# A change to a kernel

A Trainium2 kernel in raw Bass. Each change is traced through the code before it is run; then its result is given, and at the end why.

## The inputs

From the reference program:

~~~python
kernel_name = 'mk_xattn_seq_d4_seqx_r4_6a656a'
~~~

The reference program's inputs, by name, type and shape:

~~~text
x: float32 [16, 256, 256]
ctx_1024: float32 [16, 120, 256]
itok_BxS_0_255: int32 [16, 256]
mask_BxS2_bf1: bool [16, 120]
L0_xattn_Wq: float32 [256, 256]
L0_xattn_Wk: float32 [256, 256]
L0_xattn_Wv: float32 [256, 256]
L0_xattn_Wo: float32 [256, 256]
L0_xattn_g_q: float32 [256]
L0_xattn_g_c: float32 [256]
L0_xattn_g_out: float32 [256]
L1_xattn_gamma_q: float32 [256]
L1_xattn_gamma_kv: float32 [256]
L1_xattn_Wq: float32 [256, 256]
L1_xattn_Wk: float32 [256, 256]
L1_xattn_Wv: float32 [256, 256]
L1_xattn_Wo: float32 [256, 256]
L2_xattn_w_qkv: float32 [768, 256]
L2_xattn_w_sa_out: float32 [256, 256]
L2_xattn_g1: float32 [256]
L2_xattn_b1: float32 [256]
L2_xattn_wq: float32 [256, 256]
L2_xattn_wk: float32 [256, 256]
L2_xattn_wv: float32 [256, 256]
L2_xattn_w_ca_out: float32 [256, 256]
L2_xattn_g2: float32 [256]
L2_xattn_b2: float32 [256]
L2_xattn_w_ff1: float32 [1024, 256]
L2_xattn_b_ff1: float32 [1024]
L2_xattn_w_ff2: float32 [256, 1024]
L2_xattn_b_ff2: float32 [256]
L2_xattn_g3: float32 [256]
L2_xattn_b3: float32 [256]
L3_xattn_W_Q: float32 [256, 1024]
L3_xattn_W_K: float32 [256, 1024]
L3_xattn_W_V: float32 [256, 1024]
L3_xattn_W_O: float32 [1024, 256]
~~~

## The kernel

This version passes the check below. Parts that the changes do not touch are left out, as marked.

~~~python
from contextlib import ExitStack
import concourse.bass as bass
from concourse import mybir
F32 = mybir.dt.float32
BF16 = mybir.dt.bfloat16
U8 = mybir.dt.uint8
I32 = mybir.dt.int32
ALU = mybir.AluOpType
ACT = mybir.ActivationFunctionType
AX = mybir.AxisListType
B, T, D, C, H = 16, 256, 256, 120, 16
P = 128
KT_ = D // P
HD = D // H
F = 1024
# ... lines 16 to 18 left out
RING = 4
BIG = float(2 ** 100)
EPS_OF = [1e-6, 1e-6, 1.1920929e-07, 1.1920929e-07, 1e-5, 1e-5]
DEN0, DEN1 = 1e-30, 1e-6
# ... lines 23 to 30 stand in the diff
    "km": (0, 0, 0.0), "S": (0, 1, 0.85), "E": (0, 0, 0.0), "N": (0, 0, 0.0), "T": (1, 0, 0.55), "PV": (0, 1, 0.6),
    "OTT": (0, 1, 0.3), "ONT": (1, 0, 0.55), "OUT": (0, 1, 1.8), "outnorm": (0, 0, 0.2),
    "ckv": (2, 0, 1.9), "cout": (0, 0, 0.0), "cin": (0, 0, 0.0), "ckT": (0, 1, 0.3),
# ... lines 34 to 74 left out
def sequence_steps():
    s = [("load", "0", 0), ("masks", "0", 0), ("cnorm", "0", 0), ("xnorm", "0", 0), ("cT", "0", 0), ("k", "0", 0),
         ("xT", "0", 0), ("v", "0", 0), ("q", "0", 0)]
    s += attention("0")
    s += [("outnorm", "0", 0), ("k", "1", 0), ("v", "1", 0), ("xnorm", "1", 0), ("ckv", "C", 0), ("cout", "C", 0),
          ("xT", "1", 0), ("q", "1", 0)]
    s += attention("1")
    s += [("cin", "C", 0), ("xT", "S", 0), ("qkv", "S", 0), ("sout", "S", 0), ("sin", "S", 0), ("qpT", "S", 0),
          ("kpT", "S", 0)]
    s += attention("S")
    s += [("ln", "S", 0), ("ckT", "C", 0), ("xT", "C", 0), ("qc", "C", 0), ("qout", "C", 0), ("qin", "C", 0),
          ("qpT", "C", 0)]
    s += attention("C")
    s += [("ln", "C", 0), ("k3", "3", 0), ("v3", "3", 0), ("xT", "F", 0), ("f1", "F", 0), ("f2", "F", 0), ("ln", "F", 0),
          ("xT", "3", 0), ("q3", "3", 0)]
    s += attention("3")
# ... lines 91 to 113 stand in the diff
            return stack.enter_context(nc.sbuf_tensor(name, shape, dt))
        def two(name, shape, dt=F32):
            return [sb(f"{name}{s}", shape, dt) for s in range(2)]
        def sem(name):
            return stack.enter_context(nc.semaphore(name))
        def sem2(name):
            return [sem(f"{name}{s}") for s in range(2)]
        W = sb("W", [P, WCOLS])
        COLS = sb("COLS", [P, 16])
        ROW = sb("ROW", [P, len(ROWS), D])
        ID = sb("ID", [P, P])
        IDB = sb("IDB", [P, P], BF16)
# ... lines 126 to 132 stand in the diff
        KEY = sb("KEY", [P, 1])
        KEYI = sb("KEYI", [P, 1], I32)
        X = two("X", [P, 2, D])
# ... lines 136 to 138 left out
        KT = two("KT", [P, M3, C])
# ... lines 140 to 156 left out
        VAR = two("VAR", [P, 2])
        BN = two("BN", [P, 2, 6])
        MV = two("MV", [P, 2, 2])
        IDX = two("IDX", [C, T], I32)
# ... lines 161 to 171 stand in the diff
        loaded = sem2("loaded")
        masks_ready = sem2("masks_ready")
        square_done = sem2("square_done")
        rstd_ready = sem2("rstd_ready")
        cn_ready = sem2("cn_ready")
        xn_ready = sem2("xn_ready")
        km_ready = sem2("km_ready")
        exp_done = sem2("exp_done")
        recip_ready = sem2("recip_ready")
        p_scaled = sem2("p_scaled")
        moments = sem2("moments")
        x_ready = sem2("x_ready")
        yb_ready = sem2("yb_ready")
        bounced_out = sem2("bounced_out")
# ... lines 186 to 194 stand in the diff
            at += w
        def weight(name, width):
# ... lines 197 to 213 left out
        def pv(s, block):
            return VS[s] if block == "S" else VA[s]
        def by_position(s, t, n):
# ... lines 217 to 243 stand in the diff
                        sp.dma_start(MCOL[s][:, :], mask[bass.ds(n, 1), :].rearrange("a n -> n a")).then_inc(loaded[s], 16)
                        sp.dma_start(X[s][:, :, :], x[bass.ds(n, 1)].rearrange("a (t p) c -> p (a t) c", p=P))\
# ... lines 246 to 268 stand in the diff
                                             by_position(s, t, T)[k * P:(k + 1) * P]).then_inc(self_in[s], 16)
                        for k in range(2):
# ... lines 271 to 293 stand in the diff
            gp.iota(KEYI[:, :], pattern=[[0, 1]], base=0, channel_multiplier=-1).then_inc(pool, 1)
            gp.wait_ge(pool, 5)
            gp.affine_select(out=ID[:, :], in_=ID[:, :], compare_op=ALU.not_equal, fill=1.0, base=0,
                             pattern=[[-1, P]], channel_multiplier=1).then_inc(pool, 1)
            gp.affine_select(out=CAUSAL[:, :], in_=CAUSAL[:, :], compare_op=ALU.is_ge, fill=-BIG, base=0,
                             pattern=[[-1, P]], channel_multiplier=1).then_inc(consts, 1)
# ... lines 300 to 303 left out
            gp.wait_ge(pool, 8)
            gp.affine_select(out=HM[:, :], in_=HM[:, :], compare_op=ALU.is_gt, fill=0.0, base=HD,
                             pattern=[[HD, 8]], channel_multiplier=-1).then_inc(consts, 1)
            gp.affine_select(out=HM3[:, :], in_=HM3[:, :], compare_op=ALU.is_gt, fill=0.0, base=D3,
                             pattern=[[D3, 2]], channel_multiplier=-1).then_inc(consts, 1)
            gp.tensor_copy(IDB[:, :], ID[:, :]).then_inc(consts, 1)
            gp.tensor_copy(KEY[:, :], KEYI[:, :]).then_inc(consts, 1)
# ... lines 311 to 360 stand in the diff
                            src = KT[s][:, 2 * i:2 * i + 2, None, :].to_broadcast([P, 2, 2, n])
                            sel = HM3[:, None, :, None].to_broadcast([P, 2, 2, n])
                        else:
                            dst = KM[s][:, i % 2, 0:4 * n].rearrange("p (h n) -> p h n", h=4)
                            src = kt(s, blk)[:, i // 2:i // 2 + 1, :].to_broadcast([P, 4, n])
# ... lines 366 to 391 stand in the diff
                        for t in range(2):
# ... lines 393 to 403 stand in the diff
                    if st.name == "cT":
                        b = bank(a).rearrange("p (j n) -> p j n", n=P)
# ... lines 406 to 408 left out
                        ins.then_inc(a_empty, 1)
# ... lines 410 to 412 left out
                        ins.then_inc(a_empty, 1)
                    if st.name == "xT":
                        b = bank(a).rearrange("p (k n) -> p k n", n=T)
                        if blk in "01":
# ... lines 417 to 419 left out
                            ins.then_inc(a_empty, 1)
                        else:
                            act.activation(XT[s][:, :, :], b, ACT.Copy).then_inc(a_empty, 1)
                    if st.name == "q" or st.name == "qpT":
                        b = bank(a).rearrange("p (k n) -> p k n", n=T)
                        act.activation(QT[s][:, :, :], b, ACT.Copy).then_inc(a_empty, 1)
                    if st.name == "ONT":
                        b = bank(a).rearrange("p (k n) -> p k n", n=T)
                        act.activation(XT[s][:, :, :], b, ACT.Copy).then_inc(a_empty, 1)
# ... lines 429 to 435 stand in the diff
                            act.activation(VA[s][0:C, :, HD], ONEF[0:C, :], ACT.Copy)
                            act.activation(VA[s][0:C, :, 0:HD], b, ACT.Copy).then_inc(a_empty, 1)
                    if st.name == "v3":
                        for j in range(2):
                            b = bank(a + j)
                            act.activation(V3[s][0:C, j, :], b[0:C, :], ACT.Copy).then_inc(a_empty, 1)
                    if st.name == "ckv":
                        for t in range(2):
                            b = bank(a + t)[0:C, 0:D]
                            act.activation(CN[s][:, t, :], b, ACT.Copy).then_inc(a_empty, 1)
# ... lines 446 to 455 left out
                    if st.name == "f1":
                        for j in range(4):
# ... lines 458 to 462 left out
                            ins.then_inc(a_empty, 1)
                    if st.name == "q3":
                        for j in range(4):
                            b = bank(a + j)
                            act.activation(WIDE[s][:, j * 512:(j + 1) * 512], b, ACT.Copy).then_inc(a_empty, 1)
                    if st.name == "PV3":
                        b = bank(a)
# ... lines 470 to 476 stand in the diff
                            dst = PT[s][0:C, g % 2, 2 * half:2 * half + 2, 0:2, :].rearrange("p h q n -> p h (q n)")
                            act.activation(dst, PB[s][0:C, i % RING, :].rearrange("p (h n) -> p h n", h=2), ACT.Square,
                                           scale=0.25).then_inc(exp_done[s], 1)
                        else:
                            act.activation(p, p, ACT.Exp, scale=0.125 if blk == "3" else 0.25).then_inc(exp_done[s], 1)
                    if st.name == "T":
# ... lines 483 to 485 left out
                        if blk == "S" and qt == 1:
                            dst = PT[s][:, g % 2, 2 * half:2 * half + 2, 1:3, :].rearrange("p h t n -> p h (t n)")
                            act.activation(dst, b.rearrange("p (h n) -> p h n", h=2), ACT.Copy).then_inc(a_empty, 1)
                        else:
                            act.activation(PT[s][0:n, g % 2, :, qt, :], b.rearrange("p (h n) -> p h n", h=4), ACT.Copy)\
# ... lines 491 to 534 stand in the diff
                        dve.tensor_scalar(BAND[s][:, :], BAND[s][:, :], 1.0, None, ALU.is_le).then_inc(masks_ready[s], 1)
                    if st.name == "k" or st.name == "ckT":
                        b = bank(d).rearrange("p (k n) -> p k n", n=T)[:, :, 0:C]
                        dve.tensor_copy(KT[s][:, 0:2, :], b).then_inc(d_empty, 1)
                    if st.name == "kpT":
                        b = bank(d).rearrange("p (k n) -> p k n", n=T)
                        dve.tensor_copy(kt(s, "S"), b).then_inc(d_empty, 1)
                    if st.name == "k3":
                        for j in range(2):
                            b = bank(d + j)[:, 0:4 * C].rearrange("p (m n) -> p m n", m=4)
                            dve.tensor_copy(KT[s][:, 4 * j:4 * j + 4, :], b).then_inc(d_empty, 1)
                    if st.name == "S":
# ... lines 547 to 553 stand in the diff
                                    scalar=0.0, in1=BAND[s][:, :], op0=ALU.max, op1=ALU.mult)
                            ins.then_inc(d_empty, 1)
                        else:
# ... lines 557 to 560 left out
                            own(dve.tensor_reduce(NM[s][:, i % RING, 0:nh], b, AX.X, ALU.max, negate=True))
                            dve.tensor_tensor(PB[s][:, i % RING, 0:nh * n].rearrange("p (h n) -> p h n", h=nh), b,
# ... lines 563 to 569 stand in the diff
                    if st.name == "PV":
                        b = bank(d)[:, 0:T]
                        dve.tensor_copy(OT[s][:, i % 2, :], b).then_inc(d_empty, 1)
                    if st.name == "OTT":
# ... lines 574 to 577 left out
                        dve.tensor_tensor(XN[s][:, :, i * 64:(i + 1) * 64].rearrange("p t (h c) -> p t h c", h=4),
                                          b[:, :, :, 0:HD], REC[s][:, i, :, :, None].to_broadcast([P, 2, 4, HD]),
                                          ALU.mult).then_inc(d_empty, 1)
                    if st.name in ("OUT", "OUT3"):
# ... lines 582 to 608 stand in the diff
                                                        RSTD[s][:, t:t + 1], ALU.subtract, ALU.mult)
                            ins.then_inc(x_ready[s], 1)
                        else:
# ... lines 612 to 616 left out
                            for t in range(2):
                                ins = dve.scalar_tensor_tensor(out=X[s][:, t, :], in0=X[s][:, t, :],
# ... lines 619 to 636 stand in the diff
                def bank_d(d, *data):
                    pe.wait_ge(d_empty, it * ND + max([d + 1, *data]))
                    return PD[:, d % RING, :]
                def after_a(*counts):
                    pe.wait_ge(a_empty, it * NA + max(counts))
                def after_d(count):
                    pe.wait_ge(d_empty, it * ND + count)
                def product(out, lhs, rhs):
# ... lines 645 to 654 stand in the diff
                            ins = pe.transpose(b[:, j * P:j * P + C], src, ID[0:C, 0:C])
# ... lines 656 to 658 left out
                            ins = pe.transpose(b[:, j * P:j * P + C], CN[s][:, 1, j * P:(j + 1) * P], ID[0:C, 0:C])
# ... lines 660 to 673 stand in the diff
                                ins = pe.transpose(b[:, k * T + t * P:k * T + (t + 1) * P], src[:, t, k * P:(k + 1) * P], ID[:, :])
                        ins.then_inc(a_full, 1)
                    if st.name == "k":
# ... lines 677 to 682 left out
                        ins.then_inc(d_full, 1)
# ... lines 684 to 699 left out
                    if st.name == "qkv":
                        for t in range(2):
                            b = bank_a(a + t, by_a("xT", blk, 0, s))
                            product(b, [XT[s][:, k, t * P:(t + 1) * P] for k in range(2)],
                                    [WQKV[:, k, 0:2 * D] for k in range(2)]).then_inc(a_full, 1)
# ... lines 705 to 714 left out
                        ins.then_inc(a_full, 1)
# ... lines 716 to 731 stand in the diff
                        ins.then_inc(d_full, 1)
                    if st.name == "S":
                        g, qt, half = units(blk)[i]
                        if i == 0:
                            if blk == "3":
                                after_a(by_a("q3", "3", 0, s, 4))
# ... lines 738 to 753 stand in the diff
                                ins = pe.matmul(b[0:C, j * T:(j + 1) * T], KM[s][:, g % 2, h * C:(h + 1) * C],
# ... lines 755 to 760 left out
                        else:
# ... lines 762 to 767 left out
                            else:
                                pe.matmul(b.rearrange("p (h n) -> p h n", h=2), q, k[:, 2 * half:2 * half + 2, :],
                                          start=True, stop=False)
                                ins = pe.matmul(b.rearrange("p (h n) -> p h n", h=2)[:, :, P:T], IDB[:, :],
                                                CAUSAL[:, None, :].to_broadcast([P, 2, P]), start=False, stop=True)
                        ins.then_inc(d_full, 1)
# ... lines 774 to 782 stand in the diff
                            ins = pe.transpose(b[0:n, j * P:(j + 1) * P], PB[s][:, i % RING, j * n:(j + 1) * n], ID[:, :])
# ... lines 784 to 790 stand in the diff
                        if blk == "3":
# ... lines 792 to 840 left out
                    if st.name == "f2" or st.name == "OUT3":
# ... lines 842 to 851 left out
                        ins.then_inc(d_full, 1)
                    if st.name == "k3":
                        for j in range(2):
# ... lines 855 to 859 left out
                            ins.then_inc(d_full, 1)
                    if st.name == "v3":
                        for j in range(2):
# ... lines 863 to 870 stand in the diff
    from concourse.bass_utils import run_bass_kernel_spmd as run
# ... lines 872 to 881 left out
    wall = np.ascontiguousarray(np.concatenate([tiles(w) for w in parts], axis=1))
    cols = np.ascontiguousarray(np.concatenate(
        [v[n].reshape(-1, P).T for n in (L0 + "g_q", L0 + "g_c", L1 + "gamma_q", L1 + "gamma_kv", L2 + "b_ff1")], axis=1))
    rows = np.stack([v[n] for n in (L0 + "g_out", L2 + "g1", L2 + "b1", L2 + "g2", L2 + "b2", L2 + "b_ff2", L2 + "g3",
# ... lines 886 to 896 left out
~~~

## The check

Each version is built for the chip and then run in the instruction-level simulator with its race detector on. The run must end, and the outputs must be finite and agree with the reference within bounds. A version can fail by a data race, a semaphore race, a deadlock, NaN or inf, wrong values, a read of memory that it has not written, or a refusal by the build. The simulator fills memory that was never written with NaN and refuses most reads of bytes that still belong to an earlier tile.

## Change 1, to the kernel above

~~~diff
--- before.py
+++ after.py
@@ -23,8 +23,10 @@
 WIDTHS = [("q0", 512), ("k0", 512), ("v0", 512), ("o0", 512), ("q1", 512), ("k1", 512), ("v1", 512), ("o1", 512),
           ("qkv", 1536), ("so", 512), ("qc", 512), ("kvc", 1024), ("co", 512), ("f1", 2048), ("f2", 2048),
           ("Q3", 2048), ("K3", 2048), ("V3", 2048), ("O3", 2048)]
+BLOCK_WIDTHS = [("0", 2048), ("1", 2048), ("S", 2048), ("C", 2048), ("F", 4096), ("3", 8192)]
 WCOLS = sum(w for _, w in WIDTHS)
 ROWS = ["g_out", "g1", "b1", "g2", "b2", "b_ff2", "g3", "b3"]
+SPLIT_AT = ("ln", "S", 0)
 COST = {
     "load": (0, 0, 0.0), "masks": (0, 0, 0.0), "cnorm": (0, 0, 0.0), "cT": (2, 0, 0.9),
     "xnorm": (0, 0, 0.2), "xT": (1, 0, 0.6), "k": (0, 1, 0.9), "v": (1, 0, 0.9), "q": (1, 0, 1.8),
@@ -91,23 +93,54 @@
     s += [("ln", "3", 0), ("store", "3", 0)]
     return s
 class Step:
-    def __init__(self, name, block, i, slot, a, d):
-        self.name, self.block, self.i, self.slot, self.a, self.d = name, block, i, slot, a, d
-def merged_order(lag):
-    seq = sequence_steps()
-    at, clock, order, a, d = [0, 0], [0.0, float(lag)], [], 0, 0
-    while min(at) < len(seq):
-        s = 0 if at[1] == len(seq) or (at[0] < len(seq) and clock[0] <= clock[1]) else 1
-        name, block, i = seq[at[s]]
-        na, nd, cost = COST[name]
-        order.append(Step(name, block, i, s, a, d))
-        a, d = a + na, d + nd
-        clock[s] += cost
+    def __init__(self, name, block, i, slot, back, a, d):
+        self.name, self.block, self.i, self.slot, self.back, self.a, self.d = name, block, i, slot, back, a, d
+SEQUENCE = sequence_steps()
+SPLIT = SEQUENCE.index(SPLIT_AT)
+SECOND_HALF = set(SEQUENCE[SPLIT:])
+NA, ND = 2 * sum(COST[x[0]][0] for x in SEQUENCE), 2 * sum(COST[x[0]][1] for x in SEQUENCE)
+assert NA % RING == 0 and ND % RING == 0
+def merged():
+    lists = [[(x, 0, 0) for x in SEQUENCE], [(x, 1, 1) for x in SEQUENCE[SPLIT:]] + [(x, 1, 0) for x in SEQUENCE[:SPLIT]]]
+    at, clock, order = [0, 0], [0.0, 0.0], []
+    while at != [len(x) for x in lists]:
+        s = 0 if at[1] == len(lists[1]) or (at[0] < len(lists[0]) and clock[0] <= clock[1]) else 1
+        order.append(lists[s][at[s]])
+        clock[s] += COST[lists[s][at[s]][0][0]][2]
         at[s] += 1
-    return order, a, d
-ORDER, NA, ND = merged_order(14.0)
-assert NA % RING == 0 and ND % RING == 0
-FIND = {(x.name, x.block, x.i, x.slot): x for x in ORDER}
+    return order
+def numbered(order, a, d):
+    steps = []
+    for (name, block, i), slot, back in order:
+        steps.append(Step(name, block, i, slot, back, a, d))
+        a, d = a + COST[name][0], d + COST[name][1]
+    return steps, a, d
+FIRST, A1, D1 = numbered([x for x in merged() if not x[2]], 0, 0)
+LOOP, _, _ = numbered(merged(), A1, D1)
+LAST, _, _ = numbered([x for x in merged() if x[2]], A1, D1)
+PASSES = B // 2
+def table(steps):
+    found = {}
+    for x in LOOP:
+        if x.slot == 1 and not x.back:
+            found[x.name, x.block, x.i, 1, 1] = (x.a - NA, x.d - ND)
+    for x in steps:
+        found[x.name, x.block, x.i, x.slot, x.back] = (x.a, x.d)
+    return found
+VEC_OWN = {"masks": 2, "S": 1, "N": 1, "OTT": 2, "ln": 4}
+POOL_OWN = {"cnorm": 1, "xnorm": 1, "outnorm": 1, "ln": 1}
+def own_before(own):
+    before, n = {}, 0
+    for x in SEQUENCE:
+        before[x] = n
+        n += 0 if x[:2] == ("S", "1") else 2 if x[:2] == ("ln", "3") else own.get(x[0], 0)
+    return before, n
+VEC_BEFORE, VEC_N = own_before(VEC_OWN)
+POOL_BEFORE, POOL_N = own_before(POOL_OWN)
+SQUARE_NO = {("cnorm", "0"): 1, ("xnorm", "0"): 2, ("outnorm", "0"): 3, ("xnorm", "1"): 4}
+LN_NO = {"S": 1, "C": 2, "F": 3, "3": 4}
+GROUP_NO = {"0": 0, "1": 4, "S": 8, "C": 12, "3": 16}
+EXP_NO = {"0": 0, "1": 8, "S": 16, "C": 28, "3": 36}
 def build(nc, x, ctx, idx, mask, wall, cols, rows, scratch, out):
     with ExitStack() as stack:
         def sb(name, shape, dt=F32):
@@ -126,7 +159,7 @@
         CAUSAL = sb("CAUSAL", [P, P], BF16)
         HM = sb("HM", [P, 8])
         HM3 = sb("HM3", [P, 2])
-        ONEB = sb("ONEB", [1, P], BF16)
+        TOP = sb("TOP", [P, P], BF16)
         ONEF = sb("ONEF", [P, H])
         NHALF = sb("NHALF", [P, 2])
         EPS = sb("EPS", [P, len(EPS_OF)])
@@ -161,11 +194,12 @@
         BAND = two("BAND", [C, T])
         MROW = two("MROW", [1, C], U8)
         MCOL = two("MCOL", [C, 1], U8)
-        BIAS = two("BIAS", [1, C], BF16)
+        BIAS = two("BIAS", [P, C], BF16)
         MASK = two("MASK", [C, 1])
         PA = stack.enter_context(nc.psum_tensor("PA", [P, RING, 512], F32))
         PD = stack.enter_context(nc.psum_tensor("PD", [P, RING, 512], F32))
-        weights_in = sem("weights_in")
+        weights_in = {blk: sem(f"weights_in_{blk}") for blk, _ in BLOCK_WIDTHS}
+        vectors_in = sem("vectors_in")
         consts = sem("consts")
         a_full, d_full = sem("a_full"), sem("d_full")
         a_empty, d_empty = sem("a_empty"), sem("d_empty")
@@ -186,9 +220,12 @@
         self_in, ckv_in, qc_in = sem2("self_in"), sem2("ckv_in"), sem2("qc_in")
         stored = sem2("stored")
         slot_free = sem2("slot_free")
+        sync_turns = sem("sync_turns")
         stats_done = sem("stats_done")
         vec = sem("vec")
         pool = sem("pool")
+        vec_own = sem2("vec_own")
+        var_ready = sem2("var_ready")
         offsets, at = {}, 0
         for name, w in WIDTHS:
             offsets[name] = (at, w)
@@ -217,27 +254,24 @@
             flat = scratch[s, t].rearrange("n c -> (n c)")[0:n * D]
             return flat.rearrange("(h n d) -> n h d", h=H, d=HD)
         block = stack.enter_context(nc.Block())
-        class Nth:
-            def __init__(self, it):
-                self.it, self.n = it, {}
-            def __call__(self, semaphore, per, unit=1):
-                k = self.n.get(id(semaphore), 0) + 1
-                self.n[id(semaphore)] = k
-                assert k <= per, (semaphore, k, per)
-                return self.it * (per * unit) + k * unit
         N_LOAD, N_KM, N_EXP, N_L3 = 5, 5 * G, 8 * 4 + 12, 8
+        def three_passes(eng, steps_of):
+            steps_of(FIRST, 0, [0, 0], 0)
+            own = [eng.alloc_register(f"pass_of_slot{s}") for s in range(2)]
+            with eng.Fori(0, PASSES - 1) as it:
+                for r in own:
+                    eng.reg_mov(r, it)
+                steps_of(LOOP, it, [eng.snap(r) for r in own], 1)
+            steps_of(LAST, PASSES - 1, [PASSES - 1] * 2, 1)
         @block.sync
         def _(sp):
-            for a, b in ((0, 2048), (2048, 4096), (4096, 6144), (6144, 8192), (8192, 12288), (12288, 16384), (16384, WCOLS)):
-                if a == 0:
-                    sp.dma_start(COLS[:, :], cols).then_inc(weights_in, 16)
-                    sp.dma_start(ROW[:, :, :], rows.rearrange("(a r) c -> a r c", a=1).to_broadcast([P, len(ROWS), D]))\
-                      .then_inc(weights_in, 16)
-                sp.dma_start(W[:, a:b], wall[:, a:b]).then_inc(weights_in, 16)
-            with sp.Fori(0, B // 2) as it:
-                nth = Nth(it)
-                for st in ORDER:
-                    s, n = st.slot, it * 2 + st.slot
+            def steps_of(steps, it, turn, before):
+                found = table(steps)
+                def seq(per, k):
+                    return turn[st.slot] * per + (k + (before - st.back) * per)
+                for st in steps:
+                    s = st.slot
+                    n = it * 2 + (s + 2 * (before - st.back))
                     if st.name == "load":
                         sp.dma_start(CX[s][:, :], ctx[bass.ds(n, 1)].rearrange("a n c -> (a n) c")).then_inc(loaded[s], 16)
                         sp.dma_start(MROW[s][:, :], mask[bass.ds(n, 1), :]).then_inc(loaded[s], 16)
@@ -246,23 +280,24 @@
                           .then_inc(loaded[s], 16)
                         sp.dma_start(IDX[s][:, :], idx[bass.ds(n, 1), :].to_broadcast([C, T])).then_inc(loaded[s], 16)
                     if st.name == "cout":
-                        sp.wait_ge(a_empty, it * NA + FIND["ckv", "C", 0, s].a + 2 + RING)
+                        sp.wait_ge(a_empty, it * NA + found["ckv", "C", 0, s, st.back][0] + 2 + RING)
                         for t in range(2):
                             sp.dma_start(scratch[s, 3 + t, 0:C, :], CN[s][:, t, :]).then_inc(bounced_out[s], 16)
                     if st.name == "cin":
-                        sp.wait_ge(d_full, it * ND + FIND["OUT", "1", 0, s].d + 1)
-                        sp.wait_ge(bounced_out[s], it * 96 + 32)
+                        sp.wait_ge(d_full, it * ND + found["OUT", "1", 0, s, st.back][1] + 1)
+                        sp.sem_inc(sync_turns, 1)
+                        sp.wait_ge(bounced_out[s], seq(96, 32))
                         sp.dma_start(KP[s][:, :].rearrange("p (h d) -> p h d", d=HD), by_position(s, 3, C))\
                           .then_inc(ckv_in[s], 16)
                         sp.dma_start(VA[s][0:C, :, 0:HD], by_position(s, 4, C)).then_inc(ckv_in[s], 16)
                     if st.name == "sout":
-                        sp.wait_ge(a_empty, it * NA + FIND["qkv", "S", 0, s].a + 3 + RING)
+                        sp.wait_ge(a_empty, it * NA + found["qkv", "S", 0, s, st.back][0] + 3 + RING)
                         for t in range(3):
                             src = WIDE[s][:, 0:6 * D].rearrange("p (k t c) -> p k t c", k=2, t=3)[:, :, t, :]
                             sp.dma_start(scratch[s, t].rearrange("(k p) c -> p k c", p=P), src)\
                               .then_inc(bounced_out[s], 16)
                     if st.name == "sin":
-                        sp.wait_ge(bounced_out[s], it * 96 + 80)
+                        sp.wait_ge(bounced_out[s], seq(96, 80))
                         for t, dst in ((0, XT[s]), (1, XN[s])):
                             for k in range(2):
                                 sp.dma_start(dst[:, k, :].rearrange("p (h d) -> p h d", d=HD),
@@ -271,23 +306,26 @@
                             sp.dma_start(VS[s][:, k, :, 0:HD], by_position(s, 2, T)[k * P:(k + 1) * P])\
                               .then_inc(self_in[s], 16)
                     if st.name == "qout":
-                        sp.wait_ge(a_empty, it * NA + FIND["qc", "C", 0, s].a + 1 + RING)
+                        sp.wait_ge(a_empty, it * NA + found["qc", "C", 0, s, st.back][0] + 1 + RING)
                         sp.dma_start(scratch[s, 0].rearrange("(k p) c -> p k c", p=P),
                                      WIDE[s][:, 0:2 * D].rearrange("p (k c) -> p k c", k=2)).then_inc(bounced_out[s], 16)
                     if st.name == "qin":
-                        sp.wait_ge(bounced_out[s], it * 96 + 96)
+                        sp.wait_ge(bounced_out[s], seq(96, 96))
                         for k in range(2):
                             sp.dma_start(XT[s][:, k, :].rearrange("p (h d) -> p h d", d=HD),
                                          by_position(s, 0, T)[k * P:(k + 1) * P]).then_inc(qc_in[s], 16)
                     if st.name == "store":
-                        sp.wait_ge(x_ready[s], it * 5 + 5)
+                        sp.wait_ge(x_ready[s], seq(5, 5))
+                        sp.sem_inc(sync_turns, 1)
                         sp.dma_start(out[bass.ds(n, 1)].rearrange("a (t p) c -> p (a t) c", p=P), XN[s][:, :, :])\
                           .then_inc(stored[s], 16)
-                        sp.wait_ge(stored[s], it * 16 + 16)
+                        sp.wait_ge(stored[s], seq(16, 16))
                         sp.sem_inc(slot_free[s], 1)
+            three_passes(sp, steps_of)
         @block.gpsimd
         def _(gp):
             gp.memset(ID[:, :], 0.0).then_inc(pool, 1)
+            gp.memset(TOP[:, :], 0.0)
             gp.memset(CAUSAL[:, :], 0.0).then_inc(pool, 1)
             gp.memset(HM[:, :], 1.0).then_inc(pool, 1)
             gp.memset(HM3[:, :], 1.0).then_inc(pool, 1)
@@ -311,50 +349,47 @@
             gp.memset(NHALF[:, :], -0.5).then_inc(consts, 1)
             for j, eps in enumerate(EPS_OF):
                 gp.memset(EPS[:, j:j + 1], eps)
-            gp.memset(ONEB[:, :], 1.0).then_inc(consts, 1)
+            gp.memset(TOP[0:1, :], 1.0).then_inc(consts, 1)
             gp.memset(ONEF[:, :], 1.0).then_inc(consts, 1)
             gp.wait_ge(consts, 8)
-            with gp.Fori(0, B // 2) as it:
-                nth = Nth(it)
-                base = 8
-                steps_in_pass = [0]
-                def own(ins):
-                    steps_in_pass[0] += 1
-                    ins.then_inc(pool, 1)
-                    gp.wait_ge(pool, it * POOL_N + base + steps_in_pass[0])
+            def steps_of(steps, it, turn, before):
+                found = table(steps)
+                def seq(per, k):
+                    return turn[st.slot] * per + (k + (before - st.back) * per)
                 def rstd(s, n, src, eps):
                     w = src.shape[-1]
-                    own(gp.tensor_tensor(VAR[s][0:n, 0:w], src, EPS[0:n, eps:eps + w], ALU.add))
+                    gp.tensor_tensor(VAR[s][0:n, 0:w], src, EPS[0:n, eps:eps + w], ALU.add).then_inc(var_ready[s], 1)
+                    gp.wait_ge(var_ready[s], seq(POOL_N, POOL_BEFORE[st.name, st.block, st.i] + 1))
                     gp.tensor_tensor(RSTD[s][0:n, 0:w], VAR[s][0:n, 0:w], NHALF[0:n, 0:w], ALU.pow)\
                       .then_inc(rstd_ready[s], 1)
-                for st in ORDER:
+                for st in steps:
                     s, blk, i = st.slot, st.block, st.i
                     if st.name == "cnorm":
-                        gp.wait_ge(square_done[s], nth(square_done[s], 4))
+                        gp.wait_ge(square_done[s], seq(4, SQUARE_NO[st.name, blk]))
                         rstd(s, C, SS[s][0:C, 0:1].to_broadcast([C, 2]), 1)
                     if st.name == "xnorm":
-                        gp.wait_ge(square_done[s], nth(square_done[s], 4))
+                        gp.wait_ge(square_done[s], seq(4, SQUARE_NO[st.name, blk]))
                         if blk == "0":
-                            gp.wait_ge(cn_ready[s], nth(cn_ready[s], 1))
+                            gp.wait_ge(cn_ready[s], seq(1, 1))
                         rstd(s, P, SS[s][:, 2:4], 0 if blk == "0" else 2)
                     if st.name == "outnorm":
-                        gp.wait_ge(square_done[s], nth(square_done[s], 4))
+                        gp.wait_ge(square_done[s], seq(4, SQUARE_NO[st.name, blk]))
                         rstd(s, P, SS[s][:, 2:4], 0)
                     if st.name == "ln":
-                        gp.wait_ge(moments[s], nth(moments[s], 4))
+                        gp.wait_ge(moments[s], seq(4, LN_NO[blk]))
                         rstd(s, P, MV[s][:, :, 1:2].rearrange("p a b -> p (a b)"), 4)
                         if blk == "C":
-                            gp.wait_ge(x_ready[s], it * 5 + 3)
+                            gp.wait_ge(x_ready[s], seq(5, 3))
                             gp.tensor_tensor(XN[s][:, :, :], X[s][:, :, :],
                                              ROW[:, ROWS.index("b_ff2"):ROWS.index("b_ff2") + 1, :].to_broadcast([P, 2, D]),
                                              ALU.add).then_inc(yb_ready[s], 1)
                     if st.name == "km":
                         if i >= 2:
                             last = max(n for n, u in enumerate(units(blk)) if u[0] == i - 2)
-                            gp.wait_ge(d_full, it * ND + FIND["S", blk, last, s].d + 1)
+                            gp.wait_ge(d_full, it * ND + found["S", blk, last, s, st.back][1] + 1)
                         if i == 0:
-                            src = FIND[{"0": "k", "1": "k", "S": "kpT", "C": "ckT", "3": "k3"}[blk], blk, 0, s]
-                            gp.wait_ge(d_empty, it * ND + src.d + (2 if blk == "3" else 1) + RING)
+                            src = found[{"0": "k", "1": "k", "S": "kpT", "C": "ckT", "3": "k3"}[blk], blk, 0, s, st.back][1]
+                            gp.wait_ge(d_empty, it * ND + src + (2 if blk == "3" else 1) + RING)
                         n = keys(blk)
                         if blk == "3":
                             dst = KM[s][:, i % 2, 0:4 * n].rearrange("p (m h n) -> p m h n", m=2, h=2)
@@ -366,26 +401,36 @@
                             sel = HM[:, (i % 2) * 4:(i % 2) * 4 + 4, None].to_broadcast([P, 4, n])
                         gp.tensor_tensor(dst, src, sel, ALU.mult).then_inc(km_ready[s], 1)
                     if st.name == "N":
-                        gp.wait_ge(recip_ready[s], nth(recip_ready[s], N_L3))
+                        gp.wait_ge(recip_ready[s], seq(N_L3, i + 1))
                         p = PB[s][:, i % RING, 0:4 * C].rearrange("p (h n) -> p h n", h=4)
                         gp.tensor_tensor(p, p, REC[s][:, i % RING, 0, :, None].to_broadcast([P, 4, C]), ALU.mult)\
                           .then_inc(p_scaled[s], 1)
-                assert steps_in_pass[0] == POOL_N, steps_in_pass
+            three_passes(gp, steps_of)
         @block.scalar
         def _(act):
+            act.dma_start(COLS[:, :], cols).then_inc(vectors_in, 16)
+            at = 0
+            for blk, width in BLOCK_WIDTHS:
+                act.dma_start(W[:, at:at + width], wall[:, at:at + width]).then_inc(weights_in[blk], 16)
+                at += width
+                if blk == "0":
+                    act.dma_start(ROW[:, :, :], rows.rearrange("(a r) c -> a r c", a=1).to_broadcast([P, len(ROWS), D]))\
+                       .then_inc(vectors_in, 16)
             act.sem_inc(a_empty, RING)
-            act.wait_ge(weights_in, 16 * 9)
+            act.wait_ge(vectors_in, 32)
             act.wait_ge(consts, 8)
             act.wait_ge(vec, 6)
-            with act.Fori(0, B // 2) as it:
-                nth = Nth(it)
+            def steps_of(steps, it, turn, before):
+                found = table(steps)
+                def seq(per, k):
+                    return turn[st.slot] * per + (k + (before - st.back) * per)
                 def bank(a):
                     act.wait_ge(a_full, it * NA + a + 1)
                     return PA[:, a % RING, :]
-                for st in ORDER:
+                for st in steps:
                     s, blk, i, a = st.slot, st.block, st.i, st.a
                     if st.name == "cnorm":
-                        act.wait_ge(loaded[s], it * (16 * N_LOAD) + 16 * N_LOAD)
+                        act.wait_ge(loaded[s], seq(16 * N_LOAD, 16 * N_LOAD))
                         act.activation(CN[s][:, 0, :], CX[s][:, :], ACT.Square, scale=1 / 16, accum_out=SS[s][0:C, 0:1])\
                            .then_inc(square_done[s], 1)
                     if st.name == "xnorm" and blk == "0":
@@ -393,11 +438,11 @@
                             ins = act.activation(XN[s][:, t, :], X[s][:, t, :], ACT.Square, scale=1 / 16,
                                                  accum_out=SS[s][:, 2 + t:3 + t])
                         ins.then_inc(square_done[s], 1)
-                        act.wait_ge(rstd_ready[s], it * 8 + 1)
+                        act.wait_ge(rstd_ready[s], seq(8, 1))
                         act.activation(CN[s][:, 0, :], CX[s][:, :], ACT.Copy, scale=RSTD[s][0:C, 0:1])
                         act.activation(CN[s][:, 1, :], CX[s][:, :], ACT.Copy, scale=RSTD[s][0:C, 1:2])\
                            .then_inc(cn_ready[s], 1)
-                        act.wait_ge(rstd_ready[s], it * 8 + 2)
+                        act.wait_ge(rstd_ready[s], seq(8, 2))
                         for t in range(2):
                             ins = act.activation(XN[s][:, t, :], X[s][:, t, :], ACT.Copy, scale=RSTD[s][:, t:t + 1])
                         ins.then_inc(xn_ready[s], 1)
@@ -429,7 +474,7 @@
                     if st.name == "v":
                         b = bank(a)[0:C, 0:D].rearrange("p (h d) -> p h d", d=HD)
                         if blk == "0":
-                            act.wait_ge(masks_ready[s], nth(masks_ready[s], 1))
+                            act.wait_ge(masks_ready[s], seq(1, 1))
                             act.activation(VA[s][0:C, :, HD], ONEF[0:C, :], ACT.Copy, scale=MASK[s][:, 0:1])
                             act.activation(VA[s][0:C, :, 0:HD], b, ACT.Copy, scale=MASK[s][:, 0:1]).then_inc(a_empty, 1)
                         else:
@@ -470,7 +515,7 @@
                         act.activation(WIDE[s][:, i * 512:(i + 1) * 512], b, ACT.Copy).then_inc(a_empty, 1)
                     if st.name == "E":
                         g, qt, half = units(blk)[i]
-                        act.wait_ge(d_empty, it * ND + FIND["S", blk, i, s].d + 1 + RING)
+                        act.wait_ge(d_empty, it * ND + found["S", blk, i, s, st.back][1] + 1 + RING)
                         n = 4 * C if blk in "0C3" else 512
                         p = PB[s][:, i % RING, 0:n]
                         if blk == "1":
@@ -491,44 +536,48 @@
                                .then_inc(a_empty, 1)
                     if st.name == "xnorm" and blk == "1" or st.name == "outnorm":
                         if st.name == "xnorm":
-                            act.wait_ge(x_ready[s], nth(x_ready[s], 5))
-                        else:
-                            act.wait_ge(d_empty, it * ND + FIND["OUT", "0", 0, s].d + 1 + RING)
+                            act.wait_ge(x_ready[s], seq(5, 1))
+                        else:
+                            act.wait_ge(d_empty, it * ND + found["OUT", "0", 0, s, st.back][1] + 1 + RING)
                         for t in range(2):
                             ins = act.activation(XN[s][:, t, :], X[s][:, t, :], ACT.Square, scale=1 / 16,
                                                  accum_out=SS[s][:, 2 + t:3 + t])
                         ins.then_inc(square_done[s], 1)
                         if st.name == "xnorm":
-                            act.wait_ge(rstd_ready[s], it * 8 + 4)
+                            act.wait_ge(rstd_ready[s], seq(8, 4))
                             for t in range(2):
                                 ins = act.activation(XN[s][:, t, :], X[s][:, t, :], ACT.Copy, scale=RSTD[s][:, t:t + 1])
                             ins.then_inc(xn_ready[s], 1)
+            three_passes(act, steps_of)
         @block.vector
         def _(dve):
             dve.sem_inc(d_empty, RING)
             for s in range(2):
                 dve.memset(VA[s][:, :, :], 0.0).then_inc(vec, 1)
+                dve.memset(BIAS[s][:, :], 0.0)
                 dve.memset(VS[s][:, :, :, :], 0.0).then_inc(vec, 1)
-            dve.wait_ge(weights_in, 16 * 9)
+            dve.wait_ge(vectors_in, 32)
             dve.wait_ge(consts, 8)
             dve.wait_ge(vec, 4)
             for s in range(2):
                 dve.memset(VS[s][:, :, :, HD], 1.0).then_inc(vec, 1)
-            with dve.Fori(0, B // 2) as it:
-                nth = Nth(it)
-                steps_in_pass = [0]
+            def steps_of(steps, it, turn, before):
+                found = table(steps)
+                def seq(per, k):
+                    return turn[st.slot] * per + (k + (before - st.back) * per)
                 def own(ins):
-                    steps_in_pass[0] += 1
-                    ins.then_inc(vec, 1)
-                    dve.wait_ge(vec, it * VEC_N + 6 + steps_in_pass[0])
+                    count[0] += 1
+                    ins.then_inc(vec_own[s], 1)
+                    dve.wait_ge(vec_own[s], seq(VEC_N, count[0]))
                 def bank(d):
                     dve.wait_ge(d_full, it * ND + d + 1)
                     return PD[:, d % RING, :]
-                for st in ORDER:
+                for st in steps:
                     s, blk, i, d = st.slot, st.block, st.i, st.d
+                    count = [VEC_BEFORE[st.name, blk, i]]
                     if st.name == "masks":
-                        dve.wait_ge(loaded[s], it * (16 * N_LOAD) + 16 * N_LOAD)
-                        dve.tensor_scalar(BIAS[s][:, :], MROW[s][:, :], -1.0, BIG, ALU.add, ALU.mult)
+                        dve.wait_ge(loaded[s], seq(16 * N_LOAD, 16 * N_LOAD))
+                        dve.tensor_scalar(BIAS[s][0:1, :], MROW[s][:, :], -1.0, BIG, ALU.add, ALU.mult)
                         dve.tensor_copy(MASK[s][:, :], MCOL[s][:, :])
                         own(dve.tensor_scalar(BAND[s][:, :], IDX[s][:, :], KEY[0:C, 0:1], None, ALU.add))
                         own(dve.tensor_tensor(BAND[s][:, :], BAND[s][:, :], BAND[s][:, :], ALU.mult))
@@ -547,7 +596,7 @@
                         b = bank(d)
                         if blk == "1":
                             if i == 0:
-                                dve.wait_ge(masks_ready[s], nth(masks_ready[s], 1))
+                                dve.wait_ge(masks_ready[s], seq(1, 1))
                             for h in range(2):
                                 ins = dve.scalar_tensor_tensor(
                                     out=PB[s][0:C, i % RING, h * T:(h + 1) * T], in0=b[0:C, h * T:(h + 1) * T],
@@ -563,7 +612,7 @@
                                               NM[s][:, i % RING, 0:nh, None].to_broadcast([P, nh, n]), ALU.add)\
                                .then_inc(d_empty, 1)
                     if st.name == "N":
-                        dve.wait_ge(exp_done[s], it * N_EXP + 36 + i + 1)
+                        dve.wait_ge(exp_done[s], seq(N_EXP, 36 + i + 1))
                         own(dve.tensor_reduce(SUM[s][:, i % RING, 0, :],
                                               PB[s][:, i % RING, 0:4 * C].rearrange("p (h n) -> p h n", h=4), AX.X, ALU.add))
                         dve.reciprocal(REC[s][:, i % RING, 0, :], SUM[s][:, i % RING, 0, :]).then_inc(recip_ready[s], 1)
@@ -582,27 +631,26 @@
                         b = bank(d).rearrange("p (t c) -> p t c", t=2)
                         dve.tensor_tensor(X[s][:, :, :], b, X[s][:, :, :], ALU.add).then_inc(d_empty, 1)
                     if st.name == "f2":
-                        dve.wait_ge(yb_ready[s], nth(yb_ready[s], 1))
+                        dve.wait_ge(yb_ready[s], seq(1, 1))
                         b = bank(d).rearrange("p (t c) -> p t c", t=2)
                         dve.tensor_tensor(X[s][:, :, :], b, XN[s][:, :, :], ALU.add).then_inc(d_empty, 1)
                     if st.name == "outnorm":
-                        dve.wait_ge(rstd_ready[s], it * 8 + 3)
+                        dve.wait_ge(rstd_ready[s], seq(8, 3))
                         for t in range(2):
                             ins = dve.scalar_tensor_tensor(out=X[s][:, t, :], in0=X[s][:, t, :], scalar=RSTD[s][:, t:t + 1],
                                                            in1=row("g_out"), op0=ALU.mult, op1=ALU.mult)
                         ins.then_inc(x_ready[s], 1)
                     if st.name == "ln":
-                        src = FIND[{"S": ("OUT", "S"), "C": ("OUT", "C"), "F": ("f2", "F"), "3": ("OUT3", "3")}[blk]
-                                   + (0, s)]
-                        dve.wait_ge(d_empty, it * ND + src.d + 1 + RING)
+                        src = found[{"S": "OUT", "C": "OUT", "F": "f2", "3": "OUT3"}[blk], blk, 0, s, st.back][1]
+                        dve.wait_ge(d_empty, it * ND + src + 1 + RING)
                         for t in range(2):
                             own(dve.bn_stats(BN[s][:, t, :], X[s][:, t, :]))
                         dve.sem_inc(stats_done, 1)
                         for t in range(2):
                             ins = dve.bn_aggr(MV[s][:, t, :], BN[s][:, t, :])
                         ins.then_inc(moments[s], 1)
-                        dve.wait_ge(rstd_ready[s], it * 8 + {"S": 5, "C": 6, "F": 7, "3": 8}[blk])
-                        dve.wait_ge(moments[s], nth(moments[s], 4))
+                        dve.wait_ge(rstd_ready[s], seq(8, 4 + LN_NO[blk]))
+                        dve.wait_ge(moments[s], seq(4, LN_NO[blk]))
                         if blk == "3":
                             for t in range(2):
                                 ins = dve.tensor_scalar(XN[s][:, t, :], X[s][:, t, :], MV[s][:, t, 0:1],
@@ -619,18 +667,19 @@
                                                                scalar=RSTD[s][:, t:t + 1], in1=row(shift),
                                                                op0=ALU.mult, op1=ALU.add)
                             ins.then_inc(x_ready[s], 1)
-                assert steps_in_pass[0] == VEC_N, steps_in_pass
+            three_passes(dve, steps_of)
         @block.tensor
         def _(pe):
-            pe.wait_ge(weights_in, 16 * 9)
             pe.wait_ge(consts, 8)
             pe.wait_ge(vec, 6)
-            with pe.Fori(0, B // 2) as it:
-                nth = Nth(it)
+            def steps_of(steps, it, turn, before):
+                found = table(steps)
+                def seq(per, k):
+                    return turn[st.slot] * per + (k + (before - st.back) * per)
                 def by_a(name, blk, i, s, k=1):
-                    return FIND[name, blk, i, s].a + k + RING
+                    return found[name, blk, i, s, st.back][0] + k + RING
                 def by_d(name, blk, i, s, k=1):
-                    return FIND[name, blk, i, s].d + k + RING
+                    return found[name, blk, i, s, st.back][1] + k + RING
                 def bank_a(a, *data):
                     pe.wait_ge(a_empty, it * NA + max([a + 1, *data]))
                     return PA[:, a % RING, :]
@@ -645,10 +694,14 @@
                     for k in range(len(lhs)):
                         ins = pe.matmul(out, lhs[k], rhs[k], start=(k == 0), stop=(k == len(lhs) - 1))
                     return ins
-                for st in ORDER:
+                waited = set()
+                for st in steps:
                     s, blk, i, a, d = st.slot, st.block, st.i, st.a, st.d
+                    if steps is FIRST and blk not in waited:
+                        pe.wait_ge(weights_in[blk], 16)
+                        waited.add(blk)
                     if st.name == "cT":
-                        pe.wait_ge(cn_ready[s], nth(cn_ready[s], 1))
+                        pe.wait_ge(cn_ready[s], seq(1, 1))
                         b = bank_a(a)
                         for j in range(4):
                             src = CX[s][:, (j % 2) * P:(j % 2 + 1) * P] if j < 2 else CN[s][:, 0, (j % 2) * P:(j % 2 + 1) * P]
@@ -660,14 +713,14 @@
                         ins.then_inc(a_full, 1)
                     if st.name == "xT":
                         if blk in "01":
-                            pe.wait_ge(xn_ready[s], nth(xn_ready[s], 2))
+                            pe.wait_ge(xn_ready[s], seq(2, 1 + (blk == "1")))
                             src = XN[s]
                         else:
                             src = X[s]
                             if blk == "S":
                                 after_d(by_d("OUT", "1", 0, s))
                             else:
-                                pe.wait_ge(x_ready[s], it * 5 + {"C": 2, "F": 3, "3": 4}[blk])
+                                pe.wait_ge(x_ready[s], seq(5, {"C": 2, "F": 3, "3": 4}[blk]))
                         b = bank_a(a)
                         for k in range(2):
                             for t in range(2):
@@ -716,16 +769,16 @@
                     if st.name == "qpT" or st.name == "kpT":
                         if st.name == "qpT":
                             if blk == "S":
-                                pe.wait_ge(self_in[s], it * 96 + 96)
+                                pe.wait_ge(self_in[s], seq(96, 96))
                             else:
-                                pe.wait_ge(qc_in[s], it * 32 + 32)
+                                pe.wait_ge(qc_in[s], seq(32, 32))
                         src, b = (XT[s], bank_a(a)) if st.name == "qpT" else (XN[s], bank_d(d))
                         for m in range(2):
                             for t in range(2):
                                 ins = pe.transpose(b[:, m * T + t * P:m * T + (t + 1) * P], src[:, t, m * P:(m + 1) * P], ID[:, :])
                         ins.then_inc(a_full if st.name == "qpT" else d_full, 1)
                     if st.name == "ckT":
-                        pe.wait_ge(ckv_in[s], it * 32 + 32)
+                        pe.wait_ge(ckv_in[s], seq(32, 32))
                         b = bank_d(d)
                         for m in range(2):
                             ins = pe.transpose(b[:, m * T:m * T + C], KP[s][:, m * P:(m + 1) * P], ID[0:C, 0:C])
@@ -738,16 +791,16 @@
                             else:
                                 after_a(by_a("q" if blk in "01" else "qpT", blk, 0, s))
                         if i == 0 or units(blk)[i - 1][0] != g:
-                            pe.wait_ge(km_ready[s], nth(km_ready[s], N_KM))
+                            pe.wait_ge(km_ready[s], seq(N_KM, GROUP_NO[blk] + g + 1))
                         b = bank_d(d)
                         if blk in "0C":
                             if blk == "0" and i == 0:
-                                pe.wait_ge(masks_ready[s], nth(masks_ready[s], 1))
+                                pe.wait_ge(masks_ready[s], seq(1, 1))
                             ins = pe.matmul(b[:, 0:4 * C], QT[s][:, g // 2, qt * P:(qt + 1) * P], KM[s][:, g % 2, 0:4 * C],
                                             start=True, stop=(blk == "C"))
                             if blk == "0":
-                                ins = pe.matmul(b[:, 0:4 * C].rearrange("p (h n) -> p h n", h=4), ONEB[:, :],
-                                                BIAS[s][:, None, :].to_broadcast([1, 4, C]), start=False, stop=True)
+                                ins = pe.matmul(b[:, 0:4 * C].rearrange("p (h n) -> p h n", h=4), TOP[:, :],
+                                                BIAS[s][:, None, :].to_broadcast([P, 4, C]), start=False, stop=True)
                         elif blk == "1":
                             for j in range(2):
                                 h = 2 * half + j
@@ -774,9 +827,9 @@
                     if st.name == "T":
                         g, qt, half = units(blk)[i]
                         if blk == "3":
-                            pe.wait_ge(p_scaled[s], nth(p_scaled[s], N_L3))
-                        else:
-                            pe.wait_ge(exp_done[s], it * N_EXP + {"0": 0, "S": 16, "C": 28}[blk] + i + 1)
+                            pe.wait_ge(p_scaled[s], seq(N_L3, i + 1))
+                        else:
+                            pe.wait_ge(exp_done[s], seq(N_EXP, EXP_NO[blk] + i + 1))
                         n = P if blk == "S" else C
                         b = bank_a(a)
                         for j in range(4):
@@ -784,7 +837,7 @@
                         ins.then_inc(a_full, 1)
                     if st.name in ("PV", "PV3"):
                         if blk == "1":
-                            pe.wait_ge(exp_done[s], it * N_EXP + 8 + 2 * i + 2)
+                            pe.wait_ge(exp_done[s], seq(N_EXP, 8 + 2 * i + 2))
                             ready = [by_a("v", blk, 0, s)]
                         else:
                             ready = [by_a("T", blk, max(n for n, u in enumerate(units(blk)) if u[0] == i), s)]
@@ -863,8 +916,7 @@
                             b = bank_a(a + j)
                             product(b[0:C, :], [CT[s][:, k, :] for k in range(2)],
                                     [W3V[:, k, j * 512:(j + 1) * 512] for k in range(2)]).then_inc(a_full, 1)
-POOL_N = 2 * (1 + 3 + 4)
-VEC_N = 2 * (2 + 8 + 12 + 8 + 8 + 8 + 4 * 8 + 4 * 2 + 3 * 2)
+            three_passes(pe, steps_of)
 def kernel(**inputs):
     import numpy as np
     import concourse.bacc as bacc
~~~

### Trace

1. Hunks in order.
- Constants: BLOCK_WIDTHS and SPLIT_AT are added.
- Schedule: `merged_order`, ORDER and FIND go. FIRST, LOOP, LAST, `table`, `own_before`, VEC_N, POOL_N and the `*_NO` tables come in.
- Constants in SBUF: ONEB [1,P] becomes TOP [P,P], and BIAS [1,C] becomes [P,C].
- Semaphores: `weights_in` becomes one per block. `vectors_in`, `sync_turns`, `vec_own` and `var_ready` are new.
- `Nth` goes. `three_passes` runs FIRST, a Fori of PASSES - 1 trips, then LAST.
- sync: weight loads leave, counts use `seq`, two `sem_inc(sync_turns, 1)` are added.
- gpsimd: TOP memsets; `rstd` counts on `var_ready[s]`; other waits use `seq`.
- scalar: issues the COLS, W and ROW loads; waits use `seq`.
- vector: BIAS memset, `own` on `vec_own[s]`, waits use `seq`.
- tensor: weight waits per block in FIRST, `seq` counts, bias matmul over 128 rows.

2. Schedule. SPLIT is the index of ("ln","S",0). `lists[0]` is all of SEQUENCE for slot 0. `lists[1]` is slot 1's second half with back 1, then its first half with back 0. FIRST drops the back steps, so it holds slot 0's sample 0 whole and the first half of sample 1. LOOP at `it` 0 handles slot 0 with sample 2, the second half of sample 1, and the first half of sample 3. LAST finishes sample 15. With n = it*2 + s + 2*(before - back), slot 0 at `it` 6 gives 14, slot 1 forward gives 15, and LAST with it 7 and back 1 gives 15. The samples are covered.

3. Do the bank numbers of slot 1's first half, looked up as `x.a - NA`, agree with FIRST when LOOP starts? In LOOP every back step of slot 1 comes before its forward steps. The steps that follow a forward slot 1 step are therefore the same set as in FIRST. FIRST ends at A1, and LOOP ends at A1 + NA. Subtracting NA gives exactly the FIRST number, and the d numbers follow the same argument.

4. Weight waits. BLOCK_WIDTHS sums blocks 0 and 1 at 4*512, S at 1536+512, C at 512+1024+512, F at 4096 and "3" at 8192, matching WIDTHS in order. Each block has one DMA with 16, and PE does `pe.wait_ge(weights_in[blk], 16)` at the first step of that block. `ckv` carries block "C", so it waits for C's part, which holds "kvc". COLS and ROW bring `vectors_in` to 32, and scalar and vector both wait for 32. Each wait is for the full total, as the Trainium skill's page on DMA asks.

5. Bias operand. TOP is zeroed by gpsimd, then row 0 is set to 1.0 after waits on pool, and partition 0 belongs to one Q7 core in both memsets. BIAS is zeroed by vector ahead of the VS memset that increments `vec`; PE waits `vec` 6. `masks` then writes BIAS[s][0:1]. Rows 1 to 127 are 0 times 0, so the product is still the broadcast of row 0, with both operands 128 deep. There is no NaN from unwritten rows.

6. `vec_own`. Per sample: masks 2, S outside block "1" 8+12+8+8 = 36, N 8, OTT 32, ln 4 for S, C, F and 2 for "3", which is 14. The total is 92. The removed constant was 2*(2+8+12+8+8+8+32+8+6) = 2*92. The special case `2 if x[:2] == ("ln", "3")` is right for vector, whose block "3" has only the two `bn_stats` as the printed own calls in that branch.

7. `var_ready`. Does the same function fit gpsimd? `POOL_BEFORE, POOL_N = own_before(POOL_OWN)` goes through
`n += 0 if x[:2] == ("S", "1") else 2 if x[:2] == ("ln", "3") else own.get(x[0], 0)`.
POOL_OWN gives ln 1, but the middle arm is taken before `own.get`, so ("ln","3",0) adds 2.
Walk SEQUENCE: cnorm 0 adds 1 (n=1), xnorm 0 (2), outnorm 0 (3), xnorm 1 (4), ln S (5), ln C (6), ln F (7), ln 3 adds 2 (9). POOL_N is 9.
The increments come only from `rstd`: one `.then_inc(var_ready[s], 1)` per call, with one call in each of those eight steps, ln "3" included. That is 8 per sample. The removed `POOL_N = 2 * (1 + 3 + 4)` and the `seq(8, ...)` on `rstd_ready` also say 8.

8. Values by hand, slot 0.
- FIRST: turn 0, before 0, back 0. cnorm increments to 1 and waits 0+0+1 = 1. xnorm 2, outnorm 3, xnorm 1 at 4, ln S 5, ln C 6, ln F 7, ln 3: POOL_BEFORE is 7, wait 8, value 8. All pass.
- LOOP, it 0: turn 0, before 1. cnorm increments to 9 and waits for 0*9 + (0+1 + 1*9) = 10. The next increment on `var_ready[0]` stands later in the same gpsimd stream, behind this wait. No other engine increments it, so 10 is never reached.
- A middle trip and the last would be short by still more; they are not reached.

9. Could slot 1 reach its gap earlier? Its second half in LOOP it 0 has back 1: ln S waits for 0 + 4 + 1 = 5, and the value after four first-half calls plus this one is 5. Its ln 3 waits for 8 and has 8. Its forward cnorm would then wait for 10 with 9. Slot 0's cnorm stands near the head of LOOP. Either one stops gpsimd.

10. What follows the stall. `RSTD` for cnorm is not written, so `rstd_ready[0]` stays at 8. ACT waits `seq(8, 1)` = 9 before CN, `cn_ready` is not raised, and PE stops at `cT`. The kernel cannot end.

11. Remaining places. `sync_turns` has increments and no printed waiter. `exp_done` starts at 0, 8, 16, 28, 36 of 44, matching EXP_NO. `km` groups 0, 4, 8, 12, 16 fit N_KM if G is 4, whose definition is left out. SQUARE_NO numbers 1 to 4 follow sequence order. Store waits `stored` before sync goes on, so the next load of that slot comes after it. Nothing printed fails in FIRST.

12. Weighing: the only fault found is the pool count, 9 expected against 8 made, and it holds on every schedule because the next increment on `var_ready` stands behind the wait in the same gpsimd stream. It is met on the first LOOP trip, after a clean FIRST. The forecast is a hang with gpsimd waiting on `var_ready`.

Verdict before the run: it deadlocks (chance of passing: 3 in 100).

### Result

The version deadlocked.

~~~text
DeadlockException: Deadlock detected!
simulate(): machine quiescent with 8 timeline(s) still parked — deadlock:
  Core 0: PL waits for an instruction of its own.
  The program has branches, so an instruction said to be still to come may never run.
  Core 0: PL is stuck at I-471 (TensorTensor, kernel.py:363): var_ready0 (Sem156) is 9 and must be >= 10. PL I-465 (TensorTensor, kernel.py:361) adds 1 on each pass of its loop, and PL is stuck in that loop at I-471; 7 more instructions would add to it.
  Core 0: SP is stuck at I-149 (DMACopy, kernel.py:310): a_empty (Sem110) is 116 and must be >= 120. ACT I-1334 (Activation, kernel.py:453) would add 1, but comes 8 instructions after I-1320, where ACT is stuck; 183 more instructions would add to it.
  Core 0: PE is stuck at I-9265 (FusedRegOps, just before kernel.py:708): cn_ready0 (Sem120) is 1 and must be >= 2. ACT I-1321 (Activation, kernel.py:443) would add 1, but comes 1 instruction after I-1320, where ACT is stuck.
  Core 0: ACT is stuck at I-1320 (Activation, kernel.py:442): rstd_ready0 (Sem118) is 8 and must be >= 9. PL I-471 (TensorTensor, kernel.py:363) would add 1, but PL is stuck at it; 7 more instructions would add to it.
  Core 0: DVE is stuck at I-9258 (FusedRegOps, just before kernel.py:662): rstd_ready1 (Sem119) is 4 and must be >= 5. PL I-494 (TensorTensor, kernel.py:363) would add 1, but comes 9 instructions after I-471, where PL is stuck; 11 more inst
~~~

## Trying a fix

Step 7 found this fault: POOL_N is 9 against 8 increments. PL at I-471 shows it, `var_ready0` 9 against 10; the SP, PE, ACT and DVE lines follow, the message being cut in DVE's. A repair needs `own_before` to take block exceptions from each table, so VEC_N stays 92.

~~~diff
--- before.py
+++ after.py
@@ -128,5 +128,5 @@
         found[x.name, x.block, x.i, x.slot, x.back] = (x.a, x.d)
     return found
-VEC_OWN = {"masks": 2, "S": 1, "N": 1, "OTT": 2, "ln": 4}
+VEC_OWN = {"masks": 2, "S": 1, ("S", "1"): 0, "N": 1, "OTT": 2, "ln": 4, ("ln", "3"): 2}
 POOL_OWN = {"cnorm": 1, "xnorm": 1, "outnorm": 1, "ln": 1}
 def own_before(own):
@@ -134,5 +134,5 @@
     for x in SEQUENCE:
         before[x] = n
-        n += 0 if x[:2] == ("S", "1") else 2 if x[:2] == ("ln", "3") else own.get(x[0], 0)
+        n += own.get(x[:2], own.get(x[0], 0))
     return before, n
 VEC_BEFORE, VEC_N = own_before(VEC_OWN)
~~~

For gpsimd, ("ln", "3") now falls back to "ln" and adds 1, so POOL_N is 8 and the first LOOP `cnorm` of slot 0 waits for 9, the value it makes. The vector numbers stay as they were, total 92. No memory or semaphore is added. The remaining risk is a race or wrong count in LOOP or LAST that the early stall hid; the schedule and the `seq` counts look consistent, so a pass is likely. Chance of passing: 83 in 100.

The patched version passed the check.

The run confirms that eight `var_ready` increments per sample match the waits in FIRST, LOOP and LAST, and that the stall hid no second fault that this check finds; the patched version was not run on a chip. The patch cures the fault: it moves the block exceptions into `VEC_OWN`, adds no order and gives up no part of the change. Both hunks belong together, and no run tested either alone.

## Why change 1 failed

The rule, that a wait above every reachable increment never passes, comes from the code and the message. Before the change, `own` on gpsimd counted its increments as they were traced, and `assert steps_in_pass[0] == POOL_N` refused a wrong total at build time; both went. The Trainium skill's page on debugging hangs names unsatisfiable semaphore waits as a cause, so a chip would hang too (not run).

The trace in hindsight. The forecast was right, and by the real cause. Step 7 decided it by counting the table against the calls, and step 8 gave the exact pair of value and wait; both hold, and step 10's chain matches the message. Step 11's `km` check rests on `G`, whose definition is left out. The pass of the patched version settles that doubt for the simulator, along with the bank numbering of step 3 and step 5's point that there is no NaN from unwritten rows. The trace named no second fault, and the run found none.

To carry over. When per-pass semaphore totals are moved from live counting into a table function shared by several engines, recount each engine's increments per sample separately, and check whether a special case written for one engine's table is also applied to another's.
